# A change to a kernel

A Trainium2 kernel in raw Bass. Each change is traced through the code before it is run; then its result is given, and at the end why.

## The inputs

The reference program's inputs, by name, type and shape:

~~~text
L0_attn_hidden_states: float32 [4, 1024, 256]
L0_attn_Wq: float32 [256, 256]
L0_attn_bq: float32 [256]
L0_attn_Wk: float32 [256, 256]
L0_attn_bk: float32 [256]
L0_attn_Wv: float32 [256, 256]
L0_attn_bv: float32 [256]
L0_attn_Wo: float32 [256, 256]
L0_attn_bo: float32 [256]
L0_attn_emb_rel_k: float32 [1, 9, 16]
L0_attn_emb_rel_v: float32 [1, 9, 16]
L0_ffn_gate_w: float32 [256, 8]
L0_ffn_gate_b: float32 [8]
L0_ffn_w1: float32 [8, 256, 1024]
L0_ffn_w3: float32 [8, 256, 1024]
L0_ffn_w2: float32 [8, 1024, 256]
~~~

## The kernel

This version passes the check below. Parts that the changes do not touch are left out, as marked.

~~~python
import concourse.bass as bass
from concourse import mybir
from contextlib import ExitStack
F32 = mybir.dt.float32
BF16 = mybir.dt.bfloat16
F16 = mybir.dt.float16
ALU = mybir.AluOpType
ACT = mybir.ActivationFunctionType
AX = mybir.AxisListType
P = 128
NB, L, E = 4, 1024, 256
H, D = 16, 16
T = NB * L
NT = T // P
TB = L // P
KC = E // P
CH = 512
NC = T // CH
CT = CH // P
W = 4
NM = 2 * W + 1
HG = 4
NG = NB * H // HG
# ... lines 24 to 27 left out
ROWS = len(Q_PARTS) * D
MROWS = 2
SIDE = P // 2
STACK = SIDE + MROWS
ONE = 2.0 ** 15
SPREAD = 4.0
REACH = 2.0 ** 27 / SPREAD ** 2
BW = P + 2 * W
X = 8
F = 1024
FC = F // P
TS = 2 * P
XE = E + 4
NS = 2 * T // TS + X - 1
N_ZERO = NS * TS // P // 6
FAR = -1e30
LOW = -3e38
HIDE = L + (TB - 1) * P
EPS = 1e-5
def after(eng, sem, value):
    if not (isinstance(value, int) and value <= 0):
        eng.wait_ge(sem, value)
def scratch(nc):
    def dram(name, shape, dt):
        return nc.dram_tensor(name, shape, dt, kind="Internal").ap()
# ... lines 53 to 63 left out
def stacks_in(nc, ctx):
    def sems(name):
        return [ctx.enter_context(nc.semaphore(f"{name}{i}")) for i in range(2)]
    return dict(
        qs=ctx.enter_context(nc.sbuf_tensor("qs", [P, 2, HG, L], F16)),
        ks=ctx.enter_context(nc.sbuf_tensor("ks", [P, 2, HG, L], F16)),
        in1=sems("in1_"), in2=sems("in2_"))
def load_stack(eng, dr, stacks, g, u, row, came):
    for dst, src, parts in ((stacks["qs"], dr["sq"], Q_PARTS), (stacks["ks"], dr["sk"], K_PARTS)):
        src = src.rearrange("s b g h d c -> (b g) s d h c")
        for j, part in enumerate(parts):
            eng.dma_start(dst[row + j * D:row + (j + 1) * D, u], src[g, part]).then_inc(came[u], 16)
def load_window(eng, dr, t, qw, kw, came):
    q_v = dr["q"].rearrange("(n p) e -> n p e", p=P)
# ... lines 78 to 84 stand in the diff
        def ps(name, shape, dt=F32):
            return ctx.enter_context(nc.psum_tensor("a_" + name, shape, dt))
        def sem(name):
            return ctx.enter_context(nc.semaphore("a_" + name))
# ... lines 89 to 108 left out
        full = sb("full", [P, P])
        bound = sb("bound", [P, 2, E])
# ... lines 111 to 117 stand in the diff
        qrow = sb("qrow", [P, CT, E])
        krow = sb("krow", [P, CT, E])
        pT = ps("pT", [P, 2, CH])
        pqk = ps("pqk", [P, 2 * KC, CH])
        pv = ps("pv", [P, 2, CH])
        w_in, const_ok, x_in = sem("w_in"), sem("const_ok"), sem("x_in")
        dchain, var_ok, std_ok, xn_ok = sem("dchain"), sem("var_ok"), sem("std_ok"), sem("xn_ok")
        tp_ok, xnT_ok, qk_ok, v_ok, qkT_ok = sem("tp_ok"), sem("xnT_ok"), sem("qk_ok"), sem("v_ok"), sem("qkT_ok")
        rows_ok, rel_ok, qrow_ok, krow_ok = sem("rows_ok"), sem("rel_ok"), sem("qrow_ok"), sem("krow_ok")
        v_out, rel_out, bias_ok = sem("v_out"), sem("rel_out"), sem("bias_ok")
# ... lines 128 to 137 left out
        RELW = NM * H
# ... lines 139 to 142 left out
        with nc.Block() as block:
# ... lines 144 to 204 left out
            def _(pool):
                nc.gpsimd.memset(full[:], 1.0).then_inc(full_ok, 1)
                nc.gpsimd.memset(zpad[:], 0.0).then_inc(const_ok, 1)
                nc.gpsimd.memset(vx[:], 0.0).then_inc(const_ok, 1)
                pool.wait_ge(const_ok, 2)
                nc.gpsimd.memset(vx[:, :, :, D:D + 1], 1.0).then_inc(const_ok, 1)
                nc.gpsimd.memset(hmask[:], 1.0).then_inc(const_ok, 1)
                pool.wait_ge(const_ok, 4)
                nc.gpsimd.affine_select(out=hmask[:], in_=hmask[:], compare_op=ALU.is_ge, fill=0.0, base=0,
                                        pattern=[[-D, 8]], channel_multiplier=1).then_inc(const_ok, 1)
                pool.wait_ge(const_ok, 5)
                nc.gpsimd.affine_select(out=hmask[:], in_=hmask[:], compare_op=ALU.is_ge, fill=0.0, base=D - 1,
                                        pattern=[[D, 8]], channel_multiplier=-1).then_inc(const_ok, 1)
                pool.wait_ge(const_ok, 6)
                for u in range(2):
                    nc.gpsimd.memset(stacks["ks"][SIDE:STACK, u], ONE).then_inc(rows_ones, 1)
                pool.wait_ge(rows_ones, 2)
                pool.wait_ge(w_in, 16 * N_LOAD)
                nc.gpsimd.tensor_tensor(rk[:], relk[:].rearrange("p (m o) -> p m o", o=1).broadcast_to([P, NM, 8]),
                                        hmask[:].rearrange("p (o h) -> p o h", o=1).broadcast_to([P, NM, 8]),
                                        ALU.mult).then_inc(const_ok, 1)
# ... lines 226 to 229 left out
                    def link(ins, k):
                        ins.then_inc(dchain, 1)
                        dve.wait_ge(dchain, n * STEPS + k)
# ... lines 233 to 290 left out
                    def then(ins):
                        steps[0] += 1
                        ins.then_inc(size_ok, 1)
                        dve.wait_ge(size_ok, steps[0])
# ... lines 295 to 382 left out
            def _(pe):
# ... lines 384 to 433 left out
                    for k in range(KC):
                        nc.tensor.matmul(pv[:, 0, a * E:(a + 1) * E], full[:], wsq[:, a, k, :], start=(k == 0), stop=(k == KC - 1))
# ... lines 436 to 449 stand in the diff
    with ExitStack() as ctx:
        def sb(name, shape, dt=F32):
            return ctx.enter_context(nc.sbuf_tensor("t_" + name, shape, dt))
        def ps(name, shape, dt=F32):
            return ctx.enter_context(nc.psum_tensor("t_" + name, shape, dt))
        def sem(name):
            return ctx.enter_context(nc.semaphore("t_" + name))
        def sems(name):
            return [sem(f"{name}{i}") for i in range(2)]
        qs, ks, in1, in2 = stacks["qs"], stacks["ks"], stacks["in1"], stacks["in2"]
# ... lines 460 to 462 left out
        mx = sb("mx", [P, HG, TB])
        seen = sb("seen", [P, 2, L], BF16)
        mparts = sb("mparts", [P, 4, HG, TB], F16)
        mt = sb("mt", [2 * HG * TB, P], F16)
# ... lines 467 to 477 left out
        s1 = ps("s1", [P, B1, L])
        s2 = ps("s2", [P, B2, CH])
        po = ps("po", [P, CH])
        vin = sems("vin")
        zeros_ok = sem("zeros_ok")
        s1_ok, mx_ok, chain, mparts_ok, mt_ps_ok, mt_ok, m_in = (
            sem("s1_ok"), sem("mx_ok"), sem("chain"), sem("mparts_ok"), sem("mt_ps_ok"), sem("mt_ok"), sem("m_in"))
        s2_ok, exp_ok, pv_ok, ot_ok, otT_ok, oa_ok = (
            sem("s2_ok"), sem("exp_ok"), sem("pv_ok"), sem("ot_ok"), sem("otT_ok"), sem("oa_ok"))
        N_STACK = 2 * ROWS // D
# ... lines 488 to 490 left out
        def freed(g, u, n):
            return g * XS + n - 2 + (1 if u == 0 and n < 2 else 0)
# ... lines 493 to 498 stand in the diff
                first = tile * P + r * SIDE - W
                a, b = max(first, half * CH), min(first + SIDE + 2 * W, half * CH + CH)
# ... lines 501 to 506 stand in the diff
                def load1(g, u):
                    load_stack(sp, dr, stacks, g, u, 0, in1)
                def load_values(b, gg, u):
                    sp.dma_start(vx[:, u], vd[b, gg]).then_inc(vin[u], 16)
# ... lines 511 to 524 stand in the diff
                    if more1:
                        sp.wait_ge(s1_ok, X1 * (g + 2))
                        load1(g + 3, 1 - u)
                    if more2:
                        sp.wait_ge(pv_ok, 2 * TB * (g + 1))
# ... lines 530 to 535 stand in the diff
                    sp.dma_start(zeros[z], zero[:].broadcast_to([P, 6, XE])).then_inc(zero_out, 16)
                step(1, 0, 3, 1)
                for z in range(N_ZERO // 2, N_ZERO):
                    sp.dma_start(zeros[z], zero[:].broadcast_to([P, 6, XE])).then_inc(zero_out, 16)
# ... lines 540 to 550 left out
                step(13, 3, 3, 1, more1=False)
                step(14, 0, 0, 0, more1=False, more2=False)
# ... lines 553 to 558 stand in the diff
                xn_v = dr["xn"].rearrange("(c i p) e -> c p i e", p=P, i=CT)
                def products(t, u, k):
                    pool.wait_ge(win_in[u], 32 * (k + 1))
                    held = kw[:, u, :].rearrange("p (m e) -> p m e", m=NM)
                    nc.gpsimd.tensor_tensor(held, held, qw[:, u:u + 1, :].broadcast_to([P, NM, E]), ALU.mult).then_inc(mul_ok, 1)
# ... lines 564 to 580 left out
                def load_rows(m):
                    after(pool, sent[m % 2], 2 * CT * 16 * (m // 2))
                    pool.dma_start(xn[:, m % 2, :, 0:E], xn_v[m]).then_inc(xn_in[m % 2], 16)
                    nc.gpsimd.tensor_copy(xn[:, m % 2, :, E:XE], meta[:, m * CT:(m + 1) * CT, :]).then_inc(meta_ok, 1)
                def send(t):
# ... lines 586 to 593 left out
                    for k in range(2):
# ... lines 595 to 624 stand in the diff
                        last.then_inc(s1_ok, 1)
                def pass2(g, u, n):
                    half, i, h, bank = n // (TB * HG), n // HG % TB, n % HG, turn(u, n)
# ... lines 628 to 649 left out
                def output_rows(g, half):
                    pe.wait_ge(ot_ok, 2 * g + half + 1)
# ... lines 652 to 685 stand in the diff
                            output_rows(g - 1, 1)
                        if n == TB * HG + 7:
                            output_rows(g, 0)
                        for kk in range(2 * TB - 1):
                            if n == value_turn(kk):
# ... lines 691 to 707 stand in the diff
            @block.vector
# ... lines 709 to 730 stand in the diff
                    for v in range(NG // NB):
                        maxima(b, v)
                steps = [0]
                def then(ins):
                    steps[0] += 1
                    ins.then_inc(tail_ok, 1)
                    dve.wait_ge(tail_ok, steps[0])
                def take_share(tiles, heads):
# ... lines 739 to 745 stand in the diff
                then(nc.vector.scalar_tensor_tensor(out=bmax[:], in0=bmax[:], scalar=-1.0, in1=neg[:],
                                                    op0=ALU.mult, op1=ALU.min))
# ... lines 748 to 762 left out
            def _(act):
                def copy_sums(g, half):
                    act.wait_ge(pv_ok, 2 * TB * g + TB * (half + 1))
                    nc.scalar.copy(ot[:], po[:]).then_inc(ot_ok, 1)
                oa_v = oa[:].rearrange("p (b s i) (g h) v -> p b s g i h v", i=CT, s=2, h=HG)
                def keep_rows(b, v, half):
# ... lines 769 to 778 stand in the diff
                        k = n // HG
                        act.wait_ge(s2_ok, g * XS + n + 1)
                        if n % HG == 0:
                            after(act, pv_ok, g * 2 * TB + k - BP + 1)
                        nc.scalar.activation(pr[:, k % BP, n % HG], s2[:, turn(u, n)], ACT.Exp,
                                             scale=SPREAD ** -2).then_inc(exp_ok, 1)
# ... lines 785 to 790 left out
                        if n == TB * HG + 8:
                            keep_rows(b, v, 0)
# ... lines 793 to 802 stand in the diff
                for b in range(1, NB):
                    for v in range(final + 1):
# ... lines 805 to 938 stand in the diff
            return ctx.enter_context(nc.sbuf_tensor("e_" + name, shape, dt))
        def ps(name, shape, dt=F32):
            return ctx.enter_context(nc.psum_tensor("e_" + name, shape, dt))
        def sem(name):
            return ctx.enter_context(nc.semaphore("e_" + name))
        def sems(name):
            return [sem(f"{name}{i}") for i in range(2)]
        ST = TS // P
        LAG = 2
        PA = 3
# ... lines 949 to 956 left out
        ones = sb("ones", [2 * X, P])
# ... lines 958 to 971 left out
        sg = sb("sg", [P, 2, TS])
# ... lines 973 to 976 left out
        py = ps("py", [P, ST, CH])
# ... lines 978 to 991 left out
        pick = sb("pick", [P, H, M0])
# ... lines 993 to 1014 left out
        chain, on_ok, on_ps_ok, ont_ok, att_ok, res_ok = (
            sem("chain"), sem("on_ok"), sem("on_ps_ok"), sem("ont_ok"), sem("att_ok"), sem("res_ok"))
# ... lines 1017 to 1250 left out
                def link(ins):
                    ins.then_inc(chain, 1)
# ... lines 1253 to 1319 left out
                def then(ins):
                    steps[0] += 1
                    ins.then_inc(setup, 1)
                    dve.wait_ge(setup, steps[0])
# ... lines 1324 to 1354 left out
        def sb(name, shape, dt=F32):
            return ctx.enter_context(nc.sbuf_tensor("c_" + name, shape, dt))
        def sem(name):
            return ctx.enter_context(nc.semaphore("c_" + name))
# ... lines 1359 to 1365 left out
            def _(sp):
                for n in range(NC):
                    sp.dma_start(y[:, n], y_v[n]).then_inc(y_in[n], 16)
            @block.vector
            def _(dve):
                for n in range(NC):
                    dve.wait_ge(y_in[n], 16)
                    nc.vector.tensor_tensor(o[:, n], y[:, n], res[:, n * CT:(n + 1) * CT, :], ALU.add).then_inc(o_ok, 1)
            @block.scalar
            def _(act):
                for n in range(NC):
                    act.wait_ge(o_ok, n + 1)
                    act.dma_start(out_v[n], o[:, n]).then_inc(o_out, 16)
                act.wait_ge(o_out, 16 * NC)
def constants(nc, c):
    with ExitStack() as ctx:
        made = ctx.enter_context(nc.semaphore("const_made"))
# ... lines 1383 to 1386 left out
                def then(ins):
                    count[0] += 1
                    ins.then_inc(made, 1)
                    pool.wait_ge(made, count[0])
# ... lines 1391 to 1414 left out
def build(nc, x, Wq, bq, Wk, bk, Wv, bv, Wo, bo, rel_k, rel_v, gate_w, gate_b, w1, w3, w2, out, stages=9):
    with ExitStack() as ctx:
        def sb(name, shape, dt=F32):
            return ctx.enter_context(nc.sbuf_tensor(name, shape, dt))
# ... lines 1419 to 1422 left out
        dr = scratch(nc)
        band = sb("band", [P, NT, NM, H])
        oa = sb("oa", [P, NT, H, D + 1])
        dst = sb("dst", [P, NT, 2], mybir.dt.int32)
        meta = sb("meta", [P, NT, 4])
        spare = sb("spare", [P, 1])
        size = sb("size", [P, 3])
        table = sb("table", [1, NS], mybir.dt.int32)
        slot_expert = sb("slot_expert", [P, NS])
        iota_e = sb("iota_e", [P, X])
        wsum = sb("wsum", [P, 2 * X])
        with ExitStack() as early:
# ... lines 1435 to 1449 stand in the diff
_INS = ['L0_attn_hidden_states', 'L0_attn_Wq', 'L0_attn_bq', 'L0_attn_Wk', 'L0_attn_bk', 'L0_attn_Wv', 'L0_attn_bv',
        'L0_attn_Wo', 'L0_attn_bo', 'L0_attn_emb_rel_k', 'L0_attn_emb_rel_v', 'L0_ffn_gate_w', 'L0_ffn_gate_b',
# ... lines 1452 to 1466 left out
~~~

## The check

Each version is built for the chip and then run in the instruction-level simulator with its race detector on. The run must end, and the outputs must be finite and agree with the reference within bounds. A version can fail by a data race, a semaphore race, a deadlock, NaN or inf, wrong values, a read of memory that it has not written, or a refusal by the build. The simulator fills memory that was never written with NaN and refuses most reads of bytes that still belong to an earlier tile. The race detector takes semaphore waits and drains, with what follows from them, as order. Queue order serves between TensorE's matmuls and transposes, except in the row-tile case below; on another engine it does not order a compute instruction's write after an earlier compute instruction's read, whatever the distance. It also counts as data races, when nothing orders them, two engines on one PSUM bank and 32-partition quadrant, reads included; two matmuls from different row tiles of one tiling mode into one bank and quadrant; and two Pool instructions in which different Q7 cores both read or both write the same 16 partitions, the cores being counted from each operand's start partition. A wait on an engine's compute instruction covers its earlier compute instructions. Most reads of SBUF or PSUM bytes last written under another tensor's name are refused, padding included.

## Change 1, to the kernel above

~~~diff
--- before.py
+++ after.py
@@ -78,7 +78,7 @@
     k_v = dr["k"][0:T, :].rearrange("(n p) e -> n p e", p=P)
     eng.dma_start(qw, q_v[t]).then_inc(came, 16)
     eng.dma_start(kw, bass.AP(k_v[t].tensor, k_v[t].offset, [[E, P], [1, NM * E]])).then_inc(came, 16)
-def norm_and_project(nc, c, dr, x, Wq, bq, Wk, bk, Wv, bv, rel_k, gate_w, gate_b, band, dst, meta, spare, table, iota_e, slot_expert, size, w1, w3, wsum, stacks):
+def norm_and_project(nc, c, dr, x, Wq, bq, Wk, bk, Wv, bv, rel_k, gate_w, gate_b, band, logits, size, w1, w3, wsum, stacks):
     with ExitStack() as ctx:
         def sb(name, shape, dt=F32):
             return ctx.enter_context(nc.sbuf_tensor("a_" + name, shape, dt))
@@ -111,7 +111,6 @@
         most = sb("most", [P, 4])
         wone = sb("wone", [P, 2, KC, F])
         wsum_ok, wsum_in = sem("wsum_ok"), [sem(f"wsum_in{i}") for i in range(2)]
-        logits = sb("logits", [P, NT, X])
         part = [sb(f"part{i}", [P, 2 * KC, CH], F16) for i in range(PARTS)]
         vrow = sb("vrow", [P, CT, E])
         vx = sb("vx", [P, CT, H, VW])
@@ -436,14 +435,183 @@
                 nc.tensor.matmul(pv[:, 1, 0:NM], full[:], rsq[:], start=True, stop=True).then_inc(norm_ok, 1)
                 pe.wait_ge(const_ok, 7)
                 chunks(pe, chunk)
-            route(nc, block, ctx, logits, rel_out, pT, dst, meta, spare, table, iota_e, slot_expert)
-def attention(nc, c, dr, stacks, band, bmax, neg, oa, dst, meta, spare):
+class Route:
+    def __init__(self, nc, ctx, logits, dst, meta, spare, table, iota_e, slot_expert):
+        def sb(name, shape, dt=F32):
+            return ctx.enter_context(nc.sbuf_tensor("r_" + name, shape, dt))
+        def sem(name):
+            return ctx.enter_context(nc.semaphore("r_" + name))
+        I32 = mybir.dt.int32
+        self.nc, self.logits, self.dst, self.meta, self.spare = nc, logits, dst, meta, spare
+        self.table, self.iota_e, self.slot_expert = table, iota_e, slot_expert
+        self.iota_k = sb("iota_k", [P, T // TS])
+        self.iota_s = sb("iota_s", [P, NS])
+        self.iota_i = sb("iota_i", [P, NS], I32)
+        self.iota_t = sb("iota_t", [P, NT + 1], I32)
+        self.tri = sb("tri", [P, P], BF16)
+        self.ones = sb("ones", [P, P], BF16)
+        self.m = sb("m", [P, 2, NT])
+        self.eq = sb("eq", [P, NT, X])
+        self.cand = sb("cand", [P, NT, X])
+        self.first = sb("first", [P, 2, NT])
+        self.hot = sb("hot", [P, 2, NT, X])
+        self.rest = sb("rest", [P, NT, X])
+        self.gap = sb("gap", [P, NT])
+        self.eg = sb("eg", [P, NT])
+        self.sg = sb("sg", [P, NT])
+        self.chosen = sb("chosen", [P, NT, X], BF16)
+        self.counts = sb("counts", [P, 2, NT, X])
+        self.scan = sb("scan", [P, 2, NT, X])
+        self.over = sb("over", [P, X, T // TS])
+        self.slots = sb("slots", [P, X])
+        self.ends = sb("ends", [P, 2, X])
+        self.start = sb("start", [P, X])
+        self.place = sb("place", [P, NT, X])
+        self.pick = sb("pick", [P, 2, NT, X])
+        self.where = sb("where", [P, 2, NT])
+        self.past = sb("past", [P, NS, X])
+        self.made, self.chain, self.gap_ok, self.eg_ok = sem("made"), sem("chain"), sem("gap_ok"), sem("eg_ok")
+        self.chosen_ok, self.count_ok, self.dst_ok = sem("chosen_ok"), sem("count_ok"), sem("dst_ok")
+        self.steps = 0
+    CONST = 9
+    def constants(self, pool):
+        nc = self.nc
+        count = [0]
+        def then(ins):
+            count[0] += 1
+            ins.then_inc(self.made, 1)
+            pool.wait_ge(self.made, count[0])
+        then(nc.gpsimd.iota(self.iota_i[:], [[1, NS]], base=0, channel_multiplier=0))
+        then(nc.gpsimd.memset(self.tri[:], 1.0))
+        then(nc.gpsimd.memset(self.ones[:], 1.0))
+        then(nc.gpsimd.affine_select(out=self.tri[:], in_=self.tri[:], compare_op=ALU.is_gt, fill=0.0, base=0,
+                                     pattern=[[1, P]], channel_multiplier=-1))
+        then(nc.gpsimd.tensor_copy(self.iota_s[:], self.iota_i[:]))
+        then(nc.gpsimd.tensor_copy(self.iota_e[:], self.iota_i[:, 0:X]))
+        then(nc.gpsimd.iota(self.iota_t[:], [[P, NT + 1]], base=0, channel_multiplier=1))
+        then(nc.gpsimd.tensor_copy(self.meta[:, :, 0], self.iota_t[:, 0:NT]))
+        then(nc.gpsimd.tensor_copy(self.spare[:], self.iota_t[:, NT:NT + 1]))
+        assert count[0] == self.CONST
+    def gates(self, act):
+        act.wait_ge(self.gap_ok, 1)
+        self.nc.scalar.activation(self.eg[:], self.gap[:], ACT.Exp).then_inc(self.eg_ok, 1)
+    def count(self, pe, before, total):
+        pe.wait_ge(self.chosen_ok, 1)
+        chosen = self.chosen[:].rearrange("p n e -> p (n e)")
+        self.nc.tensor.matmul(before, self.tri[:], chosen, start=True, stop=True)
+        return self.nc.tensor.matmul(total, self.ones[:], chosen, start=True, stop=True)
+    def keep_counts(self, before, total):
+        self.nc.scalar.copy(self.counts[:, 0].rearrange("p n e -> p (n e)"), before)
+        self.nc.scalar.copy(self.counts[:, 1].rearrange("p n e -> p (n e)"), total).then_inc(self.count_ok, 1)
+    def choose(self, dve):
+        nc = self.nc
+        iota_e, first, hot, rest, scan, ends = self.iota_e, self.first, self.hot, self.rest, self.scan, self.ends
+        place, meta, eg, m, slot_expert = self.place, self.meta, self.eg, self.m, self.slot_expert
+        def then(ins):
+            self.steps += 1
+            ins.then_inc(self.chain, 1)
+        def over_x(a):
+            return a.rearrange("p (n o) -> p n o", o=1).broadcast_to([P, NT, X])
+        def over_n(a):
+            return a.rearrange("p (o e) -> p o e", o=1).broadcast_to([P, NT, X])
+        KMAX = T // TS
+        dve.wait_ge(self.made, self.CONST)
+        then(nc.vector.tensor_scalar(self.iota_k[:], self.iota_i[:, 0:KMAX], float(TS), None, ALU.mult))
+        yield
+        for k, src in ((0, self.logits), (1, rest)):
+            then(nc.vector.tensor_reduce(m[:, k, :], src[:], AX.X, ALU.max))
+            yield
+            then(nc.vector.tensor_tensor(self.eq[:], src[:], over_x(m[:, k, :]), ALU.is_equal))
+            yield
+            then(nc.vector.scalar_tensor_tensor(out=self.cand[:], in0=self.eq[:], scalar=-float(X), in1=over_n(iota_e[:]),
+                                                op0=ALU.mult, op1=ALU.add))
+            yield
+            then(nc.vector.tensor_reduce(first[:, k, :], self.cand[:], AX.X, ALU.min))
+            yield
+            then(nc.vector.tensor_scalar_add(first[:, k, :], first[:, k, :], float(X)))
+            yield
+            then(nc.vector.tensor_tensor(hot[:, k], over_n(iota_e[:]), over_x(first[:, k, :]), ALU.is_equal))
+            yield
+            if k == 0:
+                then(nc.vector.scalar_tensor_tensor(out=rest[:], in0=hot[:, 0], scalar=FAR, in1=self.logits[:],
+                                                    op0=ALU.mult, op1=ALU.add))
+                yield
+        nc.vector.tensor_tensor(self.chosen[:], hot[:, 0], hot[:, 1], ALU.add).then_inc(self.chosen_ok, 1)
+        yield
+        nc.vector.tensor_tensor(self.gap[:], m[:, 1, :], m[:, 0, :], ALU.subtract).then_inc(self.gap_ok, 1)
+        yield
+        dve.wait_ge(self.eg_ok, 1)
+        then(nc.vector.tensor_scalar_add(self.sg[:], eg[:], 1.0))
+        yield
+        then(nc.vector.tensor_copy(meta[:, :, 3], first[:, 0, :]))
+        yield
+        then(nc.vector.reciprocal(rest[:, :, 0], self.sg[:]))
+        yield
+        then(nc.vector.tensor_tensor(meta[:, :, 1], eg[:], rest[:, :, 0], ALU.mult))
+        yield
+        then(nc.vector.tensor_tensor(meta[:, :, 2], rest[:, :, 0], meta[:, :, 1], ALU.subtract))
+        yield
+        dve.wait_ge(self.count_ok, 1)
+        total = self.counts[:, 1]
+        then(nc.vector.tensor_copy(scan[:, 0], total))
+        yield
+        a, step = 0, 1
+        while step < NT:
+            then(nc.vector.tensor_copy(scan[:, 1 - a, 0:step, :], scan[:, a, 0:step, :]))
+            yield
+            then(nc.vector.tensor_tensor(scan[:, 1 - a, step:, :], scan[:, a, step:, :], scan[:, a, 0:NT - step, :], ALU.add))
+            yield
+            a, step = 1 - a, 2 * step
+        then(nc.vector.tensor_tensor(self.over[:], scan[:, a, NT - 1, :].rearrange("p (e o) -> p e o", o=1).broadcast_to([P, X, KMAX]),
+                                     self.iota_k[:].rearrange("p (o k) -> p o k", o=1).broadcast_to([P, X, KMAX]), ALU.is_gt))
+        yield
+        then(nc.vector.tensor_reduce(self.slots[:], self.over[:], AX.X, ALU.add))
+        yield
+        then(nc.vector.tensor_copy(ends[:, 0, :], self.slots[:]))
+        yield
+        b, step = 0, 1
+        while step < X:
+            then(nc.vector.tensor_copy(ends[:, 1 - b, 0:step], ends[:, b, 0:step]))
+            yield
+            then(nc.vector.tensor_tensor(ends[:, 1 - b, step:], ends[:, b, step:], ends[:, b, 0:X - step], ALU.add))
+            yield
+            b, step = 1 - b, 2 * step
+        then(nc.vector.tensor_tensor(self.start[:], ends[:, b, :], self.slots[:], ALU.subtract))
+        yield
+        then(nc.vector.tensor_scalar(self.start[:], self.start[:], float(TS), None, ALU.mult))
+        yield
+        then(nc.vector.tensor_tensor(place[:], scan[:, a], total, ALU.subtract))
+        yield
+        then(nc.vector.tensor_tensor(place[:], place[:], self.counts[:, 0], ALU.add))
+        yield
+        then(nc.vector.tensor_tensor(place[:], place[:], over_n(self.start[:]), ALU.add))
+        yield
+        for k in range(2):
+            then(nc.vector.tensor_tensor(self.pick[:, k], hot[:, k], place[:], ALU.mult))
+            yield
+            then(nc.vector.tensor_reduce(self.where[:, k, :], self.pick[:, k], AX.X, ALU.add))
+            yield
+        then(nc.vector.tensor_tensor(self.past[:], self.iota_s[:].rearrange("p (s o) -> p s o", o=1).broadcast_to([P, NS, X]),
+                                     ends[:, b, :].rearrange("p (o e) -> p o e", o=1).broadcast_to([P, NS, X]), ALU.is_ge))
+        yield
+        then(nc.vector.tensor_reduce(slot_expert[:], self.past[:], AX.X, ALU.add))
+        yield
+        then(nc.vector.tensor_scalar_min(slot_expert[:], slot_expert[:], float(X - 1)))
+        yield
+        then(nc.vector.tensor_copy(self.table[:], slot_expert[0:1, :]))
+        yield
+        nc.vector.tensor_copy(self.dst[:], self.where[:].rearrange("p k n -> p n k")).then_inc(self.dst_ok, 1)
+def attention(nc, c, dr, stacks, band, bmax, neg, oa, logits, dst, meta, spare, table, iota_e, slot_expert):
     XS = 2 * TB * HG
+    X1 = TB * HG
     FOLDS = 4
     MLEAD = 9
-    LEAD = 20
-    MT = (LEAD - MLEAD + 1) // 2
-    X1 = TB * HG
+    LEADS = [36 - XS] + [min(12 + 2 * (g - 1), 20) for g in range(1, NG)]
+    TURN0, TURN1 = 22, 59
+    HALF = X1 // 2
+    FIRST_ROWS = 2 * MROWS * HG
+    COUNT_AT = 3
+    ROUTE_EVERY = 4
     B1, B2, BP = 2, 3, 4
     SUMS = 5
     N_SUMS = -(-(NT + 1) // SUMS)
@@ -493,6 +661,22 @@
         def value_turn(k):
             half, i = k // TB, k % TB
             return half * TB * HG + max(3 * i + 11, HG * (i + 1) + 2)
+        def first_passed(g, n):
+            if g == 0 and n < TURN0:
+                return XS + LEADS[0] + -(-(2 - LEADS[0]) * (n + 1) // TURN0)
+            if g == 0:
+                return XS + 2 + min(-(-XS * (n + 1 - TURN0) // (TURN1 - TURN0)),
+                                    XS + max(0, -(-(LEADS[1] - 2) * (n + 1 - TURN1) // (XS - TURN1))))
+            more = LEADS[min(g + 1, NG - 1)]
+            return min(NG * XS, XS * (g + 1) + LEADS[g] + -(-(XS + more - LEADS[g]) * (n + 1) // XS))
+        def rows_turn(g):
+            return XS - MLEAD if g else TURN1
+        def rows_tile(g, half=1):
+            if g == 0:
+                return (first_passed(0, TURN0) + 1) // 2
+            return (first_passed(g - 1, rows_turn(g - 1)) + 1) // 2
+        def tile_of(n):
+            return n // CT % HG, n // HALF * CT + n % CT
         def far_pieces(tile, half):
             pieces = []
             for r in range(2):
@@ -501,6 +685,7 @@
                 if a < b:
                     pieces.append((r, a - half * CH, b - a, a - (tile * P - W)))
             return pieces
+        route = Route(nc, ctx, logits, dst, meta, spare, table, iota_e, slot_expert)
         with nc.Block() as block:
             @block.sync
             def _(sp):
@@ -511,14 +696,21 @@
                 def load2(g, b, gg, u):
                     load_stack(sp, dr, stacks, g, u, STACK, in2)
                     load_values(b, gg, u)
+                def half_maximum(u, half):
+                    sp.wait_ge(mt_ok, half + 1)
+                    for j in range(MROWS):
+                        for h in range(HG):
+                            row = (j * HG + h) * TB + half * CT
+                            sp.dma_start(qs[SIDE + j:SIDE + j + 1, u, h, half * CH:(half + 1) * CH].rearrange("o (i t) -> o i t", t=P),
+                                         mt[row:row + CT, :]).then_inc(m_in, 16)
                 def maximum(g, u):
-                    sp.wait_ge(mt_ok, g + 1)
+                    sp.wait_ge(mt_ok, g + 2)
                     for j in range(MROWS):
                         sp.dma_start(qs[SIDE + j:SIDE + j + 1, u].rearrange("o h (i t) -> o (h i) t", t=P),
-                                     mt[j * HG * TB:(j + 1) * HG * TB, :]).then_inc(m_in, 16)
+                                     mt[j * X1:(j + 1) * X1, :]).then_inc(m_in, 16)
                 zeros = dr["xs"].rearrange("(z r p) e -> z p r e", p=P, r=6)
                 load_values(0, 0, 0)
-                maximum(0, 0)
+                half_maximum(0, 0)
                 load2(1, 0, 1, 1)
                 def step(g, b2, g2, u, more1=True, more2=True):
                     maximum(g + 1, 1 - u)
@@ -530,6 +722,7 @@
                         load2(g + 2, b2, g2, u)
                 sp.wait_ge(s1_ok, X1)
                 load1(2, 0)
+                half_maximum(0, 1)
                 step(0, 0, 2, 0)
                 sp.wait_ge(zero_ok, 2)
                 for z in range(N_ZERO // 2):
@@ -553,6 +746,7 @@
                 sp.wait_ge(sums_out, 16 * N_SUMS)
             @block.gpsimd
             def _(pool):
+                route.constants(pool)
                 nc.gpsimd.memset(zero[:], 0.0).then_inc(zero_ok, 1)
                 pool.wait_ge(zero_ok, 1)
                 nc.gpsimd.tensor_copy(zero[:, 0, E:E + 1], spare[:]).then_inc(zero_ok, 1)
@@ -595,30 +789,35 @@
                         nc.gpsimd.indirect_dma_start(
                             out=dr["xs"], out_offset=bass.IndirectOffsetOnAxis(ap=dst[:, t, k:k + 1], axis=0),
                             in_=xn[:, m % 2, t % CT, :], in_offset=None).then_inc(sent[m % 2], 16)
-                load_rows(0)
-                load_rows(1)
                 for t in range(2):
                     load_window(pool, dr, t, qw[:, t, :], kw[:, t, :], win_in[t])
                 for t in range(NT):
-                    pool.wait_ge(mparts_ok, t // 3 + 1)
+                    pool.wait_ge(mparts_ok, t // 3 + 2)
                     products(t, t % 2, t // 2)
                     fold(t, t % 2)
                     if t < NT - 2:
                         load_window(pool, dr, t + 2, qw[:, t % 2, :], kw[:, t % 2, :], win_in[t % 2])
                     add_to_band(t, t % 2)
+                pool.wait_ge(route.dst_ok, 1)
+                load_rows(0)
+                load_rows(1)
                 for t in range(NT):
                     send(t)
                 for u in range(2):
                     pool.wait_ge(sent[u], 16 * NT)
             @block.tensor
             def _(pe):
-                def pass1(g, u, n):
-                    n, half = n // 2, n % 2
-                    h, i, buf = n // TB, n % TB, n % B1
+                def pass1(at):
+                    tile, half = at // 2, at % 2
+                    g, u, buf = tile // X1, tile // X1 % 2, tile % B1
+                    h, i = tile_of(tile % X1)
                     if half == 0:
-                        if n == MT or n == 0 and isinstance(g, int) and g == 1:
-                            after(pe, mt_ok, g)
-                        after(pe, mx_ok, g * X1 + n - B1 + 1)
+                        if tile % X1 == 0:
+                            pe.wait_ge(in1[u], 16 * N_STACK * (g // 2 + 1))
+                        for behind in (g - 1, g):
+                            if behind >= 0 and tile == rows_tile(behind):
+                                pe.wait_ge(mt_ok, behind + 2)
+                        after(pe, mx_ok, tile - B1 + 1)
                     last = nc.tensor.matmul(s1[:, buf, half * CH:(half + 1) * CH], qs[lows, u, h, i * P:(i + 1) * P],
                                             ks[lows, u, h, half * CH:(half + 1) * CH], start=True, stop=True, tile_position=(0, 0))
                     if half == 1:
@@ -652,34 +851,32 @@
                     for i in range(CT):
                         last = nc.tensor.transpose(po[:, i * P:(i + 1) * P], ot[:, i * P:(i + 1) * P], c["ident"][:])
                     last.then_inc(otT_ok, 1)
-                def maximum_rows(g, ahead=True):
-                    pe.wait_ge(mparts_ok, g + 1)
-                    if ahead:
-                        pe.wait_ge(mx_ok, (g + 1) * X1 + MT - 1)
-                    nc.tensor.transpose(s1[:, 0, 0:P // 2].bitcast(F16), mparts[:].rearrange("p j h i -> p (j h i)"),
+                def rows_first():
+                    pe.wait_ge(mparts_ok, 1)
+                    nc.tensor.transpose(po[:, 0:P // 2].bitcast(F16), mparts[:].rearrange("p j h i -> p (j h i)"),
                                         c["ident16"][:]).then_inc(mt_ps_ok, 1)
-                def group(g, u, k, carried=True, groups_behind=2):
-                    def first_pass(j):
-                        if j < XS:
-                            pass1(g + 1, 1 - u, j)
-                        elif groups_behind > 1:
-                            if j == XS:
-                                pe.wait_ge(in1[u], 16 * N_STACK * (k + 1))
-                            pass1(g + 2, u, j - XS)
+                def maximum_rows(g):
+                    tile = rows_tile(g)
+                    buf = tile % B1
+                    pe.wait_ge(mparts_ok, g + 2)
+                    pe.wait_ge(mx_ok, tile - B1 + 1)
+                    last = nc.tensor.transpose(s1[:, buf, 0:P // 2].bitcast(F16), mparts[:].rearrange("p j h i -> p (j h i)"),
+                                               c["ident16"][:])
+                    if g == COUNT_AT:
+                        last = route.count(pe, s1[:, buf, P:P + NT * X], s1[:, buf, CH:CH + NT * X])
+                    last.then_inc(mt_ps_ok, 1)
+                def group(g, u, k, done):
+                    carried = g > 0
                     pe.wait_ge(in2[u], 16 * N_STACK * k)
                     pe.wait_ge(vin[u], 16 * k)
-                    pe.wait_ge(m_in, 16 * MROWS * (g + 1))
-                    if not carried:
-                        pe.wait_ge(in1[1 - u], 16 * N_STACK * (k + u))
-                    done = LEAD if carried else 0
+                    pe.wait_ge(m_in, 16 * (FIRST_ROWS + MROWS * g) if g else 16 * FIRST_ROWS // 2)
                     for n in range(XS):
+                        if g == 0 and n == XS // 2:
+                            pe.wait_ge(m_in, 16 * FIRST_ROWS)
                         pass2(g, u, n)
-                        if groups_behind:
-                            upto = min(LEAD + n + 1, XS + LEAD) if carried else (
-                                min(XS, -(-XS * (n + 1) // (XS - LEAD))) + max(0, n + 1 - (XS - LEAD)))
-                            while done < upto:
-                                first_pass(done)
-                                done += 1
+                        for at in range(done, first_passed(g, n)):
+                            pass1(at)
+                        done = max(done, first_passed(g, n))
                         if n in (2, 3) and carried:
                             values(g - 1, 1 - u, 2 * TB - 1, n - 2)
                         if n == 7 and carried:
@@ -691,17 +888,17 @@
                                 values(g, u, kk, 0)
                             if n == value_turn(kk) + (1 if kk % TB >= TB - 2 else 2):
                                 values(g, u, kk, 1)
-                        if n == XS - MLEAD and groups_behind:
-                            maximum_rows(g + 1, groups_behind > 1)
-                pe.wait_ge(in1[0], 16 * N_STACK)
-                for n in range(XS):
-                    pass1(0, 0, n)
-                maximum_rows(0, False)
-                group(0, 0, 1, carried=False)
-                for g in range(1, NG - 2):
-                    group(g, g % 2, g // 2 + 1)
-                group(NG - 2, 0, NG // 2, groups_behind=1)
-                group(NG - 1, 1, NG // 2, groups_behind=0)
+                        if g == 0 and n == TURN0:
+                            maximum_rows(0)
+                        if n == rows_turn(g) and g + 1 < NG:
+                            maximum_rows(g + 1)
+                    return done
+                done = XS + LEADS[0]
+                for at in range(done):
+                    pass1(at)
+                rows_first()
+                for g in range(NG):
+                    done = group(g, g % 2, g // 2 + 1, done)
                 values(NG - 1, 1, 2 * TB - 1, 0)
                 values(NG - 1, 1, 2 * TB - 1, 1)
                 output_rows(NG - 1, 1)
@@ -709,22 +906,36 @@
             def _(dve):
                 CHAIN = 2
                 neg_v = neg[:].rearrange("p (b i) (g h) -> p b g h i", i=TB, h=HG)
+                routing = route.choose(dve)
                 def maxima(b, v):
-                    def link(ins, k):
-                        ins.then_inc(chain, 1)
-                        dve.wait_ge(chain, g * CHAIN + k)
                     g, u = NG // NB * b + v, v % 2
+                    def parts(s, before):
+                        def link(ins, k):
+                            ins.then_inc(chain, 1)
+                            dve.wait_ge(chain, before * CHAIN + k)
+                        link(nc.vector.tensor_scalar(mparts[:, 0, :, s], mx[:, :, s], -1.0 / ONE, None, ALU.mult), 1)
+                        link(nc.vector.scalar_tensor_tensor(out=mparts[:, 1, :, s], in0=mx[:, :, s], scalar=-1.0 / ONE, in1=mparts[:, 0, :, s],
+                                                            op0=ALU.mult, op1=ALU.subtract), 2)
+                        nc.vector.tensor_tensor(neg_v[:, b, v, :, s], mparts[:, 0, :, s], mparts[:, 1, :, s], ALU.add).then_inc(mparts_ok, 1)
                     for n in range(X1):
-                        h, i, buf = n // TB, n % TB, n % B1
+                        buf = n % B1
+                        h, row = tile_of(n)
                         dve.wait_ge(s1_ok, g * X1 + n + 1)
                         nc.vector.tensor_tensor_reduce(
-                            out=seen[:, buf, :], in0=s1[:, buf, :], in1=c["hide"][:, (TB - 1 - i) * P:(TB - 1 - i) * P + L],
-                            scale=1.0, scalar=LOW, op0=ALU.add, op1=ALU.max, accum_out=mx[:, h, i:i + 1]).then_inc(mx_ok, 1)
+                            out=seen[:, buf, :], in0=s1[:, buf, :], in1=c["hide"][:, (TB - 1 - row) * P:(TB - 1 - row) * P + L],
+                            scale=1.0, scalar=LOW, op0=ALU.add, op1=ALU.max, accum_out=mx[:, h, row:row + 1]).then_inc(mx_ok, 1)
+                        if g == 0 and n == HALF - 1:
+                            dve.wait_ge(mx_ok, HALF)
+                            parts(slice(0, CT), 0)
+                        if g and n % ROUTE_EVERY == 1:
+                            after(dve, route.chain, route.steps)
+                            next(routing, None)
                     dve.wait_ge(mx_ok, (g + 1) * X1)
-                    link(nc.vector.tensor_scalar(mparts[:, 0], mx[:], -1.0 / ONE, None, ALU.mult), 1)
-                    link(nc.vector.scalar_tensor_tensor(out=mparts[:, 1], in0=mx[:], scalar=-1.0 / ONE, in1=mparts[:, 0],
-                                                        op0=ALU.mult, op1=ALU.subtract), 2)
-                    nc.vector.tensor_tensor(neg_v[:, b, v], mparts[:, 0], mparts[:, 1], ALU.add).then_inc(mparts_ok, 1)
+                    if g == 0:
+                        dve.wait_ge(mt_ps_ok, 1)
+                        parts(slice(CT, TB), 1)
+                    else:
+                        parts(slice(0, TB), g + 1)
                 nc.vector.memset(mparts[:], 0.0).then_inc(zeros_ok, 1)
                 dve.wait_ge(zeros_ok, 1)
                 for b in range(NB):
@@ -739,7 +950,7 @@
                     rows = oa[:, tiles, heads, :]
                     share = neg[:, tiles, heads].rearrange("p n (h o) -> p n h o", o=1)
                     nc.vector.tensor_tensor(rows, rows, share.broadcast_to(list(rows.shape)), ALU.mult)
-                dve.wait_ge(mparts_ok, NG)
+                dve.wait_ge(mparts_ok, NG + 1)
                 then(nc.vector.tensor_scalar(neg[:], neg[:], ONE / SPREAD ** 2, None, ALU.mult))
                 dve.wait_ge(band_ok, NT)
                 then(nc.vector.tensor_reduce(bmax[:], band[:].rearrange("p n m h -> p n h m"), AX.X, ALU.max))
@@ -769,10 +980,16 @@
                     act.wait_ge(otT_ok, 2 * (NG // NB * b + v) + half + 1)
                     nc.scalar.copy(oa_v[:, b, half, v],
                                    po[:].rearrange("p (i h v) -> p i h v", h=HG, v=VW)[:, :, :, 0:D + 1]).then_inc(oa_ok, 1)
+                def keep_first():
+                    act.wait_ge(mt_ps_ok, 1)
+                    nc.scalar.copy(mt[:], po[0:2 * X1, 0:P // 2].bitcast(F16)).then_inc(mt_ok, 1)
                 def keep_maximum(g):
-                    act.wait_ge(mt_ps_ok, g + 1)
-                    after(act, m_in, 16 * MROWS * g)
-                    nc.scalar.copy(mt[:], s1[0:2 * HG * TB, 0, 0:P // 2].bitcast(F16)).then_inc(mt_ok, 1)
+                    buf = rows_tile(g) % B1
+                    act.wait_ge(mt_ps_ok, g + 2)
+                    if g == COUNT_AT:
+                        route.keep_counts(s1[:, buf, P:P + NT * X], s1[:, buf, CH:CH + NT * X])
+                    act.wait_ge(m_in, 16 * (FIRST_ROWS + MROWS * (g - 1)) if g else 16 * FIRST_ROWS // 2)
+                    nc.scalar.copy(mt[:], s1[0:2 * X1, buf, 0:P // 2].bitcast(F16)).then_inc(mt_ok, 1)
                 def exps(b, v, before=None):
                     g, u = NG // NB * b + v, v % 2
                     for n in range(XS):
@@ -793,10 +1010,14 @@
                         if g == NG - 1 and n == TB * HG + 4:
                             act.wait_ge(tail_ok, 4)
                             nc.scalar.activation(neg[:], neg[:], ACT.Exp).then_inc(share_ok, 1)
-                        if n == XS - MLEAD - 1 and not (isinstance(b, int) and g == NG - 1):
+                        if g == 0 and n == TURN0 - 1:
+                            keep_maximum(0)
+                        if g == COUNT_AT and n == HG:
+                            route.gates(act)
+                        if n == rows_turn(g) - 1 and g < NG - 1:
                             keep_maximum(g + 1)
                 final = NG // NB - 1
-                keep_maximum(0)
+                keep_first()
                 exps(0, 0)
                 for v in range(1, final + 1):
                     exps(0, v, (0, v - 1))
@@ -805,134 +1026,6 @@
                         exps(b, v, (b, v - 1) if v else (b - 1, final))
                 copy_sums(NG - 1, 1)
                 keep_rows(NB - 1, final, 1)
-def route(nc, block, ctx, logits, logits_ok, psum, dst, meta, spare, table, iota_e, slot_expert):
-    I32 = mybir.dt.int32
-    def sb(name, shape, dt=F32):
-        return ctx.enter_context(nc.sbuf_tensor("r_" + name, shape, dt))
-    def sem(name):
-        return ctx.enter_context(nc.semaphore("r_" + name))
-    KMAX = T // TS
-    iota_k = sb("iota_k", [P, KMAX])
-    iota_s = sb("iota_s", [P, NS])
-    iota_i = sb("iota_i", [P, NS], I32)
-    tri = sb("tri", [P, P], BF16)
-    ones = sb("ones", [P, P], BF16)
-    m = sb("m", [P, 2, NT])
-    eq = sb("eq", [P, NT, X])
-    cand = sb("cand", [P, NT, X])
-    first = sb("first", [P, 2, NT])
-    hot = sb("hot", [P, 2, NT, X])
-    rest = sb("rest", [P, NT, X])
-    gap = sb("gap", [P, NT])
-    eg = sb("eg", [P, NT])
-    sg = sb("sg", [P, NT])
-    chosen = sb("chosen", [P, NT, X], BF16)
-    total = sb("total", [P, NT, X])
-    scan = sb("scan", [P, 2, NT, X])
-    over = sb("over", [P, X, KMAX])
-    slots = sb("slots", [P, X])
-    ends = sb("ends", [P, 2, X])
-    start = sb("start", [P, X])
-    place = sb("place", [P, NT, X])
-    pick = sb("pick", [P, 2, NT, X])
-    where = sb("where", [P, 2, NT])
-    past = sb("past", [P, NS, X])
-    pc, pt = psum[:, 0, 0:NT * X], psum[:, 1, 0:NT * X]
-    made, chain, gap_ok, eg_ok, chosen_ok, count_ok, dst_ok = (
-        sem("made"), sem("chain"), sem("gap_ok"), sem("eg_ok"), sem("chosen_ok"), sem("count_ok"), sem("dst_ok"))
-    iota_t = sb("iota_t", [P, NT + 1], I32)
-    CONST = 9
-    def over_x(a):
-        return a.rearrange("p (n o) -> p n o", o=1).broadcast_to([P, NT, X])
-    def over_n(a):
-        return a.rearrange("p (o e) -> p o e", o=1).broadcast_to([P, NT, X])
-    @block.gpsimd
-    def _(pool):
-        count = [0]
-        def then(ins):
-            count[0] += 1
-            ins.then_inc(made, 1)
-            pool.wait_ge(made, count[0])
-        then(nc.gpsimd.iota(iota_i[:], [[1, NS]], base=0, channel_multiplier=0))
-        then(nc.gpsimd.memset(tri[:], 1.0))
-        then(nc.gpsimd.memset(ones[:], 1.0))
-        then(nc.gpsimd.affine_select(out=tri[:], in_=tri[:], compare_op=ALU.is_gt, fill=0.0, base=0,
-                                     pattern=[[1, P]], channel_multiplier=-1))
-        then(nc.gpsimd.tensor_copy(iota_s[:], iota_i[:]))
-        then(nc.gpsimd.tensor_copy(iota_e[:], iota_i[:, 0:X]))
-        then(nc.gpsimd.iota(iota_t[:], [[P, NT + 1]], base=0, channel_multiplier=1))
-        then(nc.gpsimd.tensor_copy(meta[:, :, 0], iota_t[:, 0:NT]))
-        then(nc.gpsimd.tensor_copy(spare[:], iota_t[:, NT:NT + 1]))
-    @block.vector
-    def _(dve):
-        count = [0]
-        def then(ins):
-            count[0] += 1
-            ins.then_inc(chain, 1)
-            dve.wait_ge(chain, count[0])
-        dve.wait_ge(made, CONST)
-        dve.wait_ge(logits_ok, NC)
-        then(nc.vector.tensor_scalar(iota_k[:], iota_i[:, 0:KMAX], float(TS), None, ALU.mult))
-        for k, src in ((0, logits), (1, rest)):
-            then(nc.vector.tensor_reduce(m[:, k, :], src[:], AX.X, ALU.max))
-            then(nc.vector.tensor_tensor(eq[:], src[:], over_x(m[:, k, :]), ALU.is_equal))
-            then(nc.vector.scalar_tensor_tensor(out=cand[:], in0=eq[:], scalar=-float(X), in1=over_n(iota_e[:]),
-                                                op0=ALU.mult, op1=ALU.add))
-            then(nc.vector.tensor_reduce(first[:, k, :], cand[:], AX.X, ALU.min))
-            then(nc.vector.tensor_scalar_add(first[:, k, :], first[:, k, :], float(X)))
-            then(nc.vector.tensor_tensor(hot[:, k], over_n(iota_e[:]), over_x(first[:, k, :]), ALU.is_equal))
-            if k == 0:
-                then(nc.vector.scalar_tensor_tensor(out=rest[:], in0=hot[:, 0], scalar=FAR, in1=logits[:],
-                                                    op0=ALU.mult, op1=ALU.add))
-        nc.vector.tensor_tensor(chosen[:], hot[:, 0], hot[:, 1], ALU.add).then_inc(chosen_ok, 1)
-        nc.vector.tensor_tensor(gap[:], m[:, 1, :], m[:, 0, :], ALU.subtract).then_inc(gap_ok, 1)
-        dve.wait_ge(eg_ok, 1)
-        then(nc.vector.tensor_scalar_add(sg[:], eg[:], 1.0))
-        then(nc.vector.tensor_copy(meta[:, :, 3], first[:, 0, :]))
-        then(nc.vector.reciprocal(rest[:, :, 0], sg[:]))
-        then(nc.vector.tensor_tensor(meta[:, :, 1], eg[:], rest[:, :, 0], ALU.mult))
-        then(nc.vector.tensor_tensor(meta[:, :, 2], rest[:, :, 0], meta[:, :, 1], ALU.subtract))
-        dve.wait_ge(count_ok, 1)
-        nc.vector.tensor_copy(total[:], pt.rearrange("p (n e) -> p n e", e=X))
-        then(nc.vector.tensor_copy(scan[:, 0], pt.rearrange("p (n e) -> p n e", e=X)))
-        a, step = 0, 1
-        while step < NT:
-            then(nc.vector.tensor_copy(scan[:, 1 - a, 0:step, :], scan[:, a, 0:step, :]))
-            then(nc.vector.tensor_tensor(scan[:, 1 - a, step:, :], scan[:, a, step:, :], scan[:, a, 0:NT - step, :], ALU.add))
-            a, step = 1 - a, 2 * step
-        then(nc.vector.tensor_tensor(over[:], scan[:, a, NT - 1, :].rearrange("p (e o) -> p e o", o=1).broadcast_to([P, X, KMAX]),
-                                     iota_k[:].rearrange("p (o k) -> p o k", o=1).broadcast_to([P, X, KMAX]), ALU.is_gt))
-        then(nc.vector.tensor_reduce(slots[:], over[:], AX.X, ALU.add))
-        then(nc.vector.tensor_copy(ends[:, 0, :], slots[:]))
-        b, step = 0, 1
-        while step < X:
-            then(nc.vector.tensor_copy(ends[:, 1 - b, 0:step], ends[:, b, 0:step]))
-            then(nc.vector.tensor_tensor(ends[:, 1 - b, step:], ends[:, b, step:], ends[:, b, 0:X - step], ALU.add))
-            b, step = 1 - b, 2 * step
-        then(nc.vector.tensor_tensor(start[:], ends[:, b, :], slots[:], ALU.subtract))
-        then(nc.vector.tensor_scalar(start[:], start[:], float(TS), None, ALU.mult))
-        then(nc.vector.tensor_tensor(place[:], scan[:, a], total[:], ALU.subtract))
-        then(nc.vector.tensor_tensor(place[:], place[:], pc.rearrange("p (n e) -> p n e", e=X), ALU.add))
-        then(nc.vector.tensor_tensor(place[:], place[:], over_n(start[:]), ALU.add))
-        for k in range(2):
-            then(nc.vector.tensor_tensor(pick[:, k], hot[:, k], place[:], ALU.mult))
-            then(nc.vector.tensor_reduce(where[:, k, :], pick[:, k], AX.X, ALU.add))
-        then(nc.vector.tensor_tensor(past[:], iota_s[:].rearrange("p (s o) -> p s o", o=1).broadcast_to([P, NS, X]),
-                                     ends[:, b, :].rearrange("p (o e) -> p o e", o=1).broadcast_to([P, NS, X]), ALU.is_ge))
-        then(nc.vector.tensor_reduce(slot_expert[:], past[:], AX.X, ALU.add))
-        then(nc.vector.tensor_scalar_min(slot_expert[:], slot_expert[:], float(X - 1)))
-        then(nc.vector.tensor_copy(table[:], slot_expert[0:1, :]))
-        nc.vector.tensor_copy(dst[:], where[:].rearrange("p k n -> p n k")).then_inc(dst_ok, 1)
-    @block.scalar
-    def _(act):
-        act.wait_ge(gap_ok, 1)
-        nc.scalar.activation(eg[:], gap[:], ACT.Exp).then_inc(eg_ok, 1)
-    @block.tensor
-    def _(pe):
-        pe.wait_ge(made, CONST)
-        pe.wait_ge(chosen_ok, 1)
-        nc.tensor.matmul(pc, tri[:], chosen[:].rearrange("p n e -> p (n e)"), start=True, stop=True)
-        nc.tensor.matmul(pt, ones[:], chosen[:].rearrange("p n e -> p (n e)"), start=True, stop=True).then_inc(count_ok, 1)
 def finish_and_experts(nc, c, dr, x, Wo, bo, rel_v, band, oa, w1, w3, w2, table, iota_e, slot_expert, wsum):
     with ExitStack() as ctx:
         def sb(name, shape, dt=F32):
@@ -1435,15 +1528,16 @@
             def sb_early(name, shape, dt=F32):
                 return early.enter_context(nc.sbuf_tensor(name, shape, dt))
             bmax = sb_early("bmax", [P, NT, H])
+            logits = sb_early("logits", [P, NT, X])
             neg = sb_early("neg", [P, NT, H])
             c.update(ident16=sb_early("ident16", [P, P], F16), eye=sb_early("eye", [P, 2, P], BF16),
                      far=sb_early("far", [P, 2, BW], BF16), hide=sb_early("hide", [P, HIDE], BF16))
             stacks = stacks_in(nc, early)
             constants(nc, c)
-            norm_and_project(nc, c, dr, x, Wq, bq, Wk, bk, Wv, bv, rel_k, gate_w, gate_b, band, dst, meta, spare, table, iota_e, slot_expert, size, w1, w3, wsum, stacks)
+            norm_and_project(nc, c, dr, x, Wq, bq, Wk, bk, Wv, bv, rel_k, gate_w, gate_b, band, logits, size, w1, w3, wsum, stacks)
             if stages < 2: return
             if stages == 2: return
-            attention(nc, c, dr, stacks, band, bmax, neg, oa, dst, meta, spare)
+            attention(nc, c, dr, stacks, band, bmax, neg, oa, logits, dst, meta, spare, table, iota_e, slot_expert)
             if stages < 4: return
         finish_and_experts(nc, c, dr, x, Wo, bo, rel_v, band, oa, w1, w3, w2, table, iota_e, slot_expert, wsum)
         combine(nc, dr, oa[:].rearrange("p n h v -> p n (h v)")[:, :, 0:E], out)
~~~

### Trace

1. The diff in its order.
   - `norm_and_project` loses the routing arguments. `logits` moves to `build` as an early tensor.
   - `route(...)` becomes class `Route`. It holds r_ buffers, the semaphores `made`, `chain`, `gap_ok`, `eg_ok`, `chosen_ok`, `count_ok`, `dst_ok`, and a generator `choose`.
   - Attention gets `LEADS`, `TURN0`, `TURN1`, `COUNT_AT = 3`, `ROUTE_EVERY = 4`, `first_passed`, `rows_turn`, `rows_tile`, `tile_of`.
   - SP: `half_maximum` is added and `maximum` waits `mt_ok` g+2.
   - Pool: `route.constants` comes first, and `load_rows` moves behind `dst_ok`.
   - PE: `pass1(at)` takes a global index; `rows_first`, `maximum_rows` and `group` are rewritten.
   - DVE: `maxima` gets half parts for group 0 and routing steps.
   - ACT: `keep_first` comes before the first `exps`; `keep_maximum` and `gates` are placed in `exps`.

2. Numbers: XS = 64, X1 = 32, HALF = 16, NG = 16, LEADS = [-28, 12, 14, 16, 18, 20, ...], FIRST_ROWS = 16. PE begins with at 0..35, tiles 0..17. `tile_of` over n = 0..15 gives heads 0..3 with rows 0..3, the first half. DVE then runs `parts(slice(0, CT), 0)` and `mparts_ok` is 1.

3. Is the first maximum in order? `rows_first` waits `mparts_ok` 1, and that wait covers the earlier zero memset of `mparts`. It transposes into `po`. `keep_first` waits `mt_ps_ok` 1 and copies 64 partitions into `mt`. Row (j*4+h)*8 in `half_maximum` matches the flattening "p (j h i)". There are 8 DMAs, so `m_in` is 128, equal to `16 * FIRST_ROWS // 2`. The later use of `po` by `values` depends on exponentials that ACT issues after `keep_first`. The deciding lines of `values` are left out; nothing printed contradicts this.

4. Can the second half of group 0 stick? `first_passed(0, 21)` = 36 + 30 = 66 and `first_passed(0, 22)` = 68, so `rows_tile(0)` = 34, buffer 0. `maximum_rows(0)` waits `mparts_ok` 2 and `mx_ok` 33. Tile 32 was issued by n = 21, so DVE can reach 33. Tile 34 then waits `mt_ok` 2 through `tile == rows_tile(behind)`. ACT gives it after n = 21. DVE's second `parts` waits `mt_ps_ok` 1, already met, and its chain counts are 3 and 4. SP's `half_maximum(0, 1)` brings `m_in` to 256, which PE awaits at n = 32. No cycle here.

5. Group 1's rows: `rows_turn(0)` = 59, `first_passed(0, 59)` = 66 + 66 = 132, tile 66, buffer 0. PE waits `mparts_ok` 3 and `mx_ok` 65; maxima(1) covers tiles 32..63, all issued. ACT's `keep_maximum(1)` sits after n = 58, and its `m_in` 256 has been met. Is `mparts` overwritten too soon? `parts` of group 1 follows `s1_ok` 64, whose tile comes after tile 34 and therefore after the transpose on PE. That closes.

6. Next, when does DVE run each routing step? The line is `if g and n % ROUTE_EVERY == 1:` with `next(routing, None)`, so n = 1, 5, ..., 29: eight steps for each group from 1 on. Counting yields: step 1 is `iota_k`; steps 2 to 8 are k = 0 (seven with `rest`); steps 9 to 14 are k = 1; step 15 is `chosen`; step 16 is `gap`; step 17 begins with `dve.wait_ge(self.eg_ok, 1)`; steps 18 to 21 are the `meta` work; step 22 begins with `dve.wait_ge(self.count_ok, 1)`. In total 55, below 8*15 = 120, so all are emitted.

7. Placing them: steps 1..8 fall in maxima(1) and 9..16 in maxima(2), with `gap` at n = 29 of group 2. Step 17 falls in maxima(3) at n = 1, right after the maximum of tile 97. Step 22 falls in maxima(3) at n = 21, after tile 117. DVE cannot go past either wait; the instructions behind it, including later maxima, stay behind it. The Trainium skill says VectorE's queue is strict FIFO.

8. Who raises `eg_ok`? Only `route.gates(act)`, under `if g == COUNT_AT and n == HG` in `exps`, where g is ACT's own group. ACT must first pass `act.wait_ge(s2_ok, g * XS + n + 1)` = 3*64 + 5 = 197, so PE must have run pass2 of group 3 up to n = 4.

9. Can PE reach group 3 while DVE holds after tile 97? `pass1` waits `after(pe, mx_ok, tile - B1 + 1)`. Tile 99 needs `mx_ok` 98, which is tiles 0..97, so it passes. Tile 100 needs 99, and tile 98's maximum stands behind the `eg_ok` wait. Tile 100 is at = 200. In group 1, `first_passed(1, n)` = 128 + 12 + ceil(66*(n+1)/64). At n = 58 this is 140 + 61 = 201, so at = 200 is demanded there. PE stops in group 1, n = 58, and pass2 has reached only 64 + 59 = 123 of the 197 needed.

10. Could `maximum_rows(2)` or another increment free it? That call comes earlier, at n = 55: `mparts_ok` 4 comes from maxima(2), complete by then. It frees tile `rows_tile(2)` = (140 + 58 + 1)//2 = 99 and nothing of `eg_ok`. ACT is in group 1 awaiting further `s2_ok`. The cycle is DVE on `eg_ok`, ACT on `s2_ok`, PE on `mx_ok`, with DVE owing `mx_ok`. Each of these three waits has a single producer engine.

11. A second cycle lies behind it. `count_ok` comes from `keep_counts` inside `keep_maximum(3)`, after `maximum_rows(3)`, which waits `mparts_ok` 5, the end of maxima(3). DVE's step 22 waits `count_ok` in the middle of maxima(3). So even with `eg_ok` met, this wait could never be met.

12. Remaining places. Routing chain order: `after(dve, route.chain, route.steps)` precedes every step, and the uncounted `chosen` and `gap` only read settled `hot` and `m`. `logits` is written under its one name in the first stage. PSUM: s1 takes 4 banks, s2 3, po 1, eight in all. `count` would write `before` into the transpose's bank at columns 128..383 and `total` into the next bank, 256 columns each, within one bank. Pool's constants are linked by `made`; its `dst_ok` wait only extends the stall. The SBUF total cannot be formed.

13. Weighing: the `eg_ok` cycle is fixed by instruction order and holds on every schedule, around PE group 1, n = 58. No race or unwritten read was found before that point. The forecast is that the run stops with DVE, ACT and PE waiting on each other.

Verdict before the run: it deadlocks (chance of passing: 4 in 100).

### Result

The version deadlocked.

~~~text
DeadlockException: Deadlock detected!
simulate(): machine quiescent with 55 timeline(s) still parked — deadlock:
  core 0 I-10220: parked on SemWait { wait: SyncWait { sync_type: semaphore, id: 177, ant_name: Some("r_eg_ok"), wait_mode: sem_ge_imm, wait_value: Some(1), wait_reg: None }, receive_overhead_ns: 7 }
  core 0 I-11590: parked on SemWait { wait: SyncWait { sync_type: semaphore, id: 168, ant_name: Some("t_s2_ok"), wait_mode: sem_ge_imm, wait_value: Some(124), wait_reg: None }, receive_overhead_ns: 8 }
  core 0 I-1597: parked on SemWait { wait: SyncWait { sync_type: semaphore, id: 170, ant_name: Some("t_pv_ok"), wait_mode: sem_ge_imm, wait_value: Some(32), wait_reg: None }, receive_overhead_ns: 0 }
  core 0 I-2003: parked on SemWait { wait: SyncWait { sync_type: semaphore, id: 164, ant_name: Some("t_mparts_ok"), wait_mode: sem_ge_imm, wait_value: Some(5), wait_reg: None }, receive_overhead_ns: 8 }
[cut]
~~~

## Trying a fix

Steps 7 to 10 found it: `r_eg_ok` 1 is DVE's wait, and `t_s2_ok` 124 is ACT's, after PE's 123rd pass2. The message is cut. A repair can put both routing waits, step 11's too, behind the maxima that PE needs; idle turns do this in one place.

~~~diff
--- before.py
+++ after.py
@@ -541,4 +541,6 @@
         nc.vector.tensor_tensor(self.gap[:], m[:, 1, :], m[:, 0, :], ALU.subtract).then_inc(self.gap_ok, 1)
         yield
+        for _ in range(12):
+            yield
         dve.wait_ge(self.eg_ok, 1)
         then(nc.vector.tensor_scalar_add(self.sg[:], eg[:], 1.0))
~~~

The `eg_ok` wait moves to turn 29, group 4, n = 17, after tile 145; PE needs `mx_ok` 137 before pass2 (3, 4). The `count_ok` wait moves to group 5, n = 5; `maximum_rows(3)` needs `mx_ok` 131 and `mparts_ok` 5. All 67 turns fit in 120, so `dst_ok` still comes. No buffer is added. The risk is a hidden second fault in `po` or the left-out waits, since the run stopped in group 1. Chance of passing: 83 in 100.

The patched version passed the check.

The run confirms that the patched version ends with right values and without a reported race in the simulator; it was not run on a chip. The patch cures the fault: twelve idle turns put both waits behind the maxima that their producers need. By the count ten would do, which puts the first wait at n = 9, after tile 137. The step that raises `dst_ok` moves from call 55, which the deadlocked version never executed, to call 67.

## Why change 1 failed

The rule is that a wait in a queue may stand only ahead of work that its producer does not need. It comes from the code's waits and from the strict FIFO that the Trainium skill gives for VectorE.

Before the change `route` ran after the chunks, with no maxima behind its waits in that block, and its ACT and PE parts waited only on Pool's constants and on routing work that DVE issues ahead of its own waits for them.

A chip would hang too: the Trainium skill names unsatisfiable semaphore waits as a cause of hangs.

The trace in hindsight. The forecast was right. Steps 6 to 10 decided it.

Step 5 is right in its counts but incomplete in its reason: "`mx_ok` 65; maxima(1) covers tiles 32..63, all issued". The count 65 needs tiles 0..64, and tile 64 belongs to maxima(2). It is issued by n = 58, where `first_passed` gives 130, so the conclusion stands.

Step 11's second cycle was real by the code, though the run stopped before it. The patched version lacks it: `count_ok` is awaited in group 5, at n = 5, after maxima(3) has ended.

Step 3 left `values` open. The patched version differs in none of the lines that use `po`, and the check found no fault there.

To carry over. When work is spread as single steps through a loop of other work in the same queue, place each step that waits by its call number, and check that the increment it awaits needs nothing that the same queue issues after that wait.
